# A change to a kernel

A Trainium2 kernel in raw Bass. Each change is traced through the code before it is run; then its result is given, and at the end why.

## The inputs

From the reference program:

~~~python
kernel_name = 'mk_seq_postln_d1_jaxref_r8_af30f6'
~~~

The reference program's inputs, by name, type and shape:

~~~text
L0_attn_x: float32 [2, 512, 256]
L0_attn_W_qkvz: float32 [256, 12288]
L0_attn_W_ba: float32 [256, 64]
L0_attn_conv_w: float32 [8192, 4]
L0_attn_dt_bias: float32 [32]
L0_attn_A_log: float32 [32]
L0_attn_norm_w: float32 [128]
L0_attn_W_out: float32 [4096, 256]
L0_ffn_Wr: float32 [256, 12]
L0_ffn_br: float32 [12]
L0_ffn_w1: float32 [12, 256, 640]
L0_ffn_b1: float32 [12, 640]
L0_ffn_w2: float32 [12, 640, 256]
L0_ffn_b2: float32 [12, 256]
L0_ffn_Wp1: float32 [256, 128]
L0_ffn_bp1: float32 [128]
L0_ffn_Wp2: float32 [128, 1]
L0_ffn_bp2: float32 [1]
~~~

## The kernel

This version passes the check below. Parts that the changes do not touch are left out, as marked.

~~~python
from contextlib import ExitStack
from dataclasses import dataclass
from typing import Callable
import concourse.bass as bass
from concourse import mybir
from concourse.alu_op_type import AluOpType as ALU
F32 = mybir.dt.float32
F16 = mybir.dt.float16
BF16 = mybir.dt.bfloat16
I32 = mybir.dt.int32
U32 = mybir.dt.uint32
ACT = mybir.ActivationFunctionType
AX = mybir.AxisListType.X
P = 128
B, S, H = 2, 512, 256
NK, NV, D = 16, 32, 128
R = NV // NK
HT = H // P
M = B * S // P
CH = S // P
U = M * R
TAPS = 4
# ... lines 23 to 26 left out
LNBETA, GAMMA, KAPPA, TOTAL, LOGG_HIGH, LOGG_LOW = range(GATES)
E, TOPK, I = 12, 3, 640
IT = I // P
HP = H // 2
PARTS = [(0, 0), (0, 1), (1, 0)]
SCALE = 64.0
# ... lines 33 to 95 left out
GATE_BANKS = (4, 2)
# ... lines 97 to 273 left out
def attention(nc, ins, y_tok, const, ones, ident16, zero, bank, sb, sem, experts):
# ... lines 275 to 297 left out
    Z = sb("Z", [P, U, P])
# ... lines 299 to 321 left out
    half = sb("half", [P, U])
# ... lines 323 to 330 left out
    xT = Z[:].rearrange("p u t -> p (u t)").rearrange("p (a t) -> p a t", a=HT)
# ... lines 332 to 336 left out
    ba_in, const_in, mask_in, gate_in, acc_in, wq_in, wz_in, wo_in = map(sem, (
        "ba_in", "const_in", "mask_in", "gate_in", "acc_in", "wq_in", "wz_in", "wo_in"))
    xT_in = [sem(f"xT_in{b}") for b in range(B)]
    x16_high, x16_low, made, gate_step = map(sem, ("x16_high", "x16_low", "made", "gate_step"))
    qkv_high, qkv_low, z_high, z_low, out_high, out_low = map(sem, (
        "qkv_high", "qkv_low", "z_high", "z_low", "out_high", "out_low"))
    tap_in = [sem(f"tap_in{par}") for par in range(2)]
    oT_in = [sem(f"oT_in{g}") for g in range(4)]
    full = {b: sem(f"bank{b}_full") for b in range(2, 8)}
    free = {b: sem(f"bank{b}_free") for b in range(2, 8)}
    proj_full, tap0_done, tap_done, silu_done, sq_done, rs_ready = map(sem, (
        "proj_full", "tap0_done", "tap_done", "silu_done", "sq_done", "rs_ready"))
    scaled, cleared = sem("scaled"), sem("cleared")
    zeroed, clear_rows = experts.zeroed, experts.clear_rows
    unit_ready = sem("unit_ready")
    ss_ready, rs_sum = sem("ss_ready"), sem("rs_sum")
    gc_ready, gl_ready, p_ready, aT_ready, aH_ready, aL_ready, res_high = map(sem, (
        "gc_ready", "gl_ready", "p_ready", "aT_ready", "aH_ready", "aL_ready", "res_high"))
    kd_ready, sq_out, sum_done, rso_ready, gated, oo_high, oo_low = map(sem, (
# ... lines 356 to 359 left out
        last = {}
# ... lines 361 to 395 left out
    def sync(sp):
# ... lines 397 to 421 left out
        def clear():
            sp.wait_ge(cleared, 1)
            for rows in clear_rows:
                sp.dma_start(rows, zero[:].unsqueeze(1).broadcast_to([P, rows.shape[1], P])).then_inc(zeroed, 16)
        xT_dram = ins["xT"].rearrange("(a p) t -> p a t", p=P)
        sp.dma_start(w_ba, ins["W_ba"].rearrange("(a p) n -> p a n", p=P)).then_inc(ba_in, 16)
        sp.dma_start(xT[:, :, columns(0)], xT_dram[:, :, columns(0)]).then_inc(xT_in[0], 16)
        load(0, 0, "qkv")
        sp.dma_start(xT[:, :, columns(1)], xT_dram[:, :, columns(1)]).then_inc(xT_in[1], 16)
# ... lines 431 to 455 left out
    def tensor(pe):
        mm, turn = nc.tensor.matmul, nc.tensor.transpose
# ... lines 458 to 464 left out
        def gate_rows(b):
            for m in range(b * CH, (b + 1) * CH):
                for a in range(HT):
                    last = mm(bank[:, GATE_BANKS[0], m * 64:(m + 1) * 64], xT[:, a, m * P:(m + 1) * P], w_ba[:, a, :],
                              start=(a == 0), stop=(a == HT - 1))
            return last
        def gate_rest():
            pe.wait_ge(xT_in[1], 16)
            gate_rows(1).then_inc(gate_step, 1)
# ... lines 474 to 542 left out
        def start(n, par, g):
            pe.wait_ge(aH_ready, 4 * n + g + 1)
            out = take(n, "st", g)
            for j in range(4):
                at = slice(j * P, (j + 1) * P)
# ... lines 548 to 582 left out
        def residual(n, par, g):
# ... lines 584 to 586 left out
            for j in range(4):
                u, at = 4 * g + j, slice(j * P, (j + 1) * P)
# ... lines 589 to 599 left out
        def finish_z(n, par, g):
            is_free(pe, n, ("res", g), ("once", g), taking=("Z", g))
            out = take(n, "Z", g)
            for j in range(4):
                u, at = 4 * g + j, slice(j * P, (j + 1) * P)
# ... lines 605 to 675 left out
    def scalar(act):
        do = nc.scalar.activation
        def high_x(b):
            act.wait_ge(xT_in[b], 16)
            do(x16[:, 0, :, b * S:(b + 1) * S], xT[:, :, b * S:(b + 1) * S], ACT.Copy).then_inc(x16_high, 1)
        def second_half():
            high_x(1)
        def gate_terms():
            act.wait_ge(gate_step, 5)
            do(gsc[:, 2:4], gsc[:, 2:4], ACT.Exp, scale=-1.0).then_inc(gate_step, 1)
# ... lines 686 to 688 left out
            do(gsc[:, 2:4], gsc[:, 2:4], ACT.Ln, bias=1.0).then_inc(gate_step, 1)
        def gate_powers():
            act.wait_ge(gate_step, 13)
            for which in (GAMMA, KAPPA, TOTAL):
                if which == KAPPA:
                    src = kappa_arg
                else:
                    src = bank[:, GATE_BANKS[which == GAMMA], 0:256].rearrange("p (n u) -> p n u", n=NK)
                do(gates[:, :, which].rearrange("p n m r -> p n (m r)"), src, ACT.Exp).then_inc(gate_step, 1)
        high_x(0)
        def split(n, par, which):
            if which == "qkv":
# ... lines 701 to 703 left out
                do(qkv16[:, 0], w_qkv[:], ACT.Copy, scale=SCALE).then_inc(qkv_high, 1)
            elif which == "z":
                act.wait_ge(wz_in, 16 * n + 16)
                is_full(act, n, ("z", 3, 1))
                do(z16[:, 0], w_z[:], ACT.Copy, scale=SCALE).then_inc(z_high, 1)
            else:
# ... lines 710 to 713 left out
                do(out16[:, 0], w_out[:], ACT.Copy, scale=normw[:, 0:1]).then_inc(out_high, 1)
# ... lines 715 to 730 left out
        def silu(n, par, t):
            i = TILES.index(t)
            act.wait_ge(tap_done, 12 * n + 3 * i + 3)
            if t:
                do(con[:, i % 2], con[:, i % 2], ACT.Silu, scale=1.0 / SCALE).then_inc(silu_done, 1)
# ... lines 736 to 764 left out
        def decays(n, par, g):
# ... lines 766 to 770 left out
            for j in range(4):
                m, r = 2 * g + j // 2, j % 2
                last = do(decay[:, g % 2, j // 2, r], at_bank("decay", g)[:, j * P:(j + 1) * P], ACT.Exp,
                          bias=gc[:, par, LNBETA, m, r:r + 1])
            freed(last, "decay", g)
        def high_part(n, par, g):
            act.wait_ge(unit_ready, 4 * n + g + 1)
            is_full(act, n, ("res", g, 1))
            do(aH[:, 4 * g:4 * g + 4], aT[:, g % 2], ACT.Copy).then_inc(aH_ready, 1)
# ... lines 780 to 782 left out
        def turn_level(n, par, lh):
# ... lines 784 to 786 left out
            src = at_bank("turn", lh).rearrange("p (q b) -> p q b", b=b)
# ... lines 788 to 790 left out
        def residual(n, par, g):
            is_full(act, n, ("res", g), ("Z", g, 1))
            do(res0[:, g], quads(at_bank("res", g)), ACT.Copy, scale=-1.0).then_inc(res_high, 1)
# ... lines 794 to 804 left out
        def qs(n, par, c):
# ... lines 806 to 808 left out
            for b in range(B):
                for r in range(R):
                    at = slice((b * R + r) * P, (b * R + r + 1) * P)
                    last = do(qss[:, c % 2, b, r], at_bank("qs", c)[:, at], ACT.Copy,
                              scale=gc[:, par, GAMMA, b * CH + c, r:r + 1])
            freed(last, "qs", c)
        def solve(n, par, c):
            is_full(act, n, ("solve", c), ("pdl", c - 1) if c else ("pdl", CH - 1, 1))
            freed(do(dl[:].rearrange("p b r d -> p (b r d)"), at_bank("solve", c), ACT.Copy,
                     scale=-1.0 if c else 1.0), "solve", c)
# ... lines 819 to 838 left out
        def weigh(n, par, g):
# ... lines 840 to 842 left out
            do(oo16[:, g, 0], oo[:, 4 * g:4 * g + 4], ACT.Copy).then_inc(oo_high, 1)
# ... lines 844 to 853 left out
    def vector(dve):
        tt, ts, stt = nc.vector.tensor_tensor, nc.vector.tensor_scalar, nc.vector.scalar_tensor_tensor
        nc.vector.memset(ones[:], 1.0).then_inc(made, 1)
        def low_x(b):
            dve.wait_ge(x16_high, b + 1)
            at = slice(b * S, (b + 1) * S)
            tt(x16[:, 1, :, at], xT[:, :, at], x16[:, 0, :, at], ALU.subtract).then_inc(x16_low, 1)
        def second_half():
# ... lines 862 to 870 left out
            ts(normw[:], normw[:], SCALE, None, ALU.mult).then_inc(scaled, 1)
        both = gsc.rearrange("p i m n r -> p (i m n r)")
        arg, soft = both[:, 0:512], both[:, 512:1024]
        def gate_terms():
# ... lines 875 to 878 left out
            ts(gsc[:, 0], rows[:, :, :, 0:R], -1.0, None, ALU.mult).then_inc(gate_step, 1)
            bias = dtA[:, 0].rearrange("p (n r) -> p n r", n=NK).unsqueeze(1).broadcast_to([P, M, NK, R])
            tt(gsc[:, 1], rows[:, :, :, R:2 * R], bias, ALU.add).then_inc(gate_step, 1)
            dve.wait_ge(gate_step, 4)
            stt(out=soft, in0=arg, scalar=-1.0, in1=arg, op0=ALU.mult, op1=ALU.max).then_inc(gate_step, 1)
            dve.wait_ge(gate_step, 8)
            stt(out=soft, in0=arg, scalar=0.0, in1=soft, op0=ALU.max, op1=ALU.add).then_inc(gate_step, 1)
            ts(dtA[:, 1], dtA[:, 1], -1.0, None, ALU.mult).then_inc(gate_step, 1)
# ... lines 887 to 892 left out
        def gate_args():
            dve.wait_ge(gate_step, 12)
            dve.wait_ge(made, 2)
            tt(kappa_arg, bank[:, GATE_BANKS[1], 256:512].rearrange("p (n u) -> p n u", n=NK),
               gates[:, :, LNBETA].rearrange("p n m r -> p n (m r)"), ALU.add).then_inc(gate_step, 1)
            logg16 = logg_half[:, 0:NK * U]
            nc.vector.tensor_copy(lower16[:], lower)
            ts(logg16, logg_all, -60000.0, None, ALU.max).then_inc(made, 1)
# ... lines 901 to 903 left out
            stt(out=gates[:, :, LOGG_LOW].rearrange("p n m r -> p n (m r)"),
                in0=logg_all.rearrange("p (n u) -> p n u", n=NK), scalar=-60000.0,
                in1=logg16.rearrange("p (n u) -> p n u", n=NK), op0=ALU.max, op1=ALU.subtract).then_inc(made, 1)
# ... lines 907 to 909 left out
        def split(n, par, which):
            if which == "qkv":
                dve.wait_ge(qkv_high, n + 1)
                stt(out=qkv16[:, 1], in0=w_qkv[:], scalar=SCALE, in1=qkv16[:, 0],
                    op0=ALU.mult, op1=ALU.subtract).then_inc(qkv_low, 1)
            elif which == "z":
                dve.wait_ge(z_high, n + 1)
                stt(out=z16[:, 1], in0=w_z[:], scalar=SCALE, in1=z16[:, 0],
                    op0=ALU.mult, op1=ALU.subtract).then_inc(z_low, 1)
            else:
# ... lines 920 to 922 left out
                stt(out=out16[:, 1], in0=w_out[:], scalar=normw[:, 0:1], in1=out16[:, 0],
                    op0=ALU.mult, op1=ALU.subtract).then_inc(out_low, 1)
        def tap(n, par, t):
            i = TILES.index(t)
            dve.wait_ge(tap0_done, 4 * n + i + 1)
            for k in range(1, TAPS):
# ... lines 929 to 931 left out
                stt(out=out, in0=bank[:, 0:B, 0:S - k], scalar=taps[:, par, t, TAPS - 1 - k:TAPS - k],
                    in1=out, op0=ALU.mult, op1=ALU.add).then_inc(tap_done, 1)
# ... lines 934 to 986 left out
        def ks(n, par, c):
            is_full(dve, n, ("ks", c))
            for b in range(B):
                for r in range(R):
                    m = b * CH + c
                    at = slice((b * R + r) * P, (b * R + r + 1) * P)
# ... lines 993 to 996 left out
        def su(n, par, c):
# ... lines 998 to 1000 left out
            else:
                is_full(dve, n, ("su", c), ("qs", c))
                for b in range(B):
                    for r in range(R):
                        at = slice((b * R + r) * P, (b * R + r + 1) * P)
# ... lines 1006 to 1018 left out
        def sum_squares(n, par, c):
# ... lines 1020 to 1022 left out
            nc.vector.tensor_reduce(sso[:].rearrange("p (b c r) -> p b c r", b=B, c=CH)[:, :, c], sqo[:, c % 2],
                                    AX, ALU.add).then_inc(sum_done, 1)
            if c == CH - 1:
                dve.wait_ge(sum_done, 5 * n + CH)
                s = sso[:].rearrange("p (m r) -> p m r", r=R)
                stt(out=s, in0=s, scalar=1.0 / P, in1=epsw[:, par].unsqueeze(2).broadcast_to([P, M, R]),
                    op0=ALU.mult, op1=ALU.add).then_inc(sum_done, 1)
# ... lines 1030 to 1055 left out
    def gpsimd(pool):
        tt = nc.gpsimd.tensor_tensor
        nc.gpsimd.memset(zero[:], 0.0).then_inc(cleared, 1)
        nc.gpsimd.memset(floor[:], P * EPS)
        nc.gpsimd.memset(half[:], -0.5).then_inc(rso_ready, 1)
        pool.wait_ge(rso_ready, 1)
        pool.wait_ge(const_in, 16)
        def norm(n, par, t):
            pool.wait_ge(ss_ready, n + 1)
            is_free(pool, n, ("tok", 0, 1), ("tok", 1, 1))
            tt(rs[:], ss[:], floor[:], ALU.add).then_inc(rs_sum, 1)
            pool.wait_ge(rs_sum, n + 1)
            tt(rs[:], rs[:], half[:, 0:M], ALU.pow).then_inc(rs_ready, 1)
# ... lines 1069 to 1076 left out
        def weights(n, par, g):
            is_free(pool, n, ("decay", g), ("kk", g))
            is_full(pool, n, ("pdl", 2 * (g % 2) + 1, 2))
            tt(pT[:, par, 4 * g:4 * g + 4].rearrange("p (m r) d -> p m r d", m=2),
               kkm[:, g % 2, :, 1].unsqueeze(2).broadcast_to([P, 2, R, P]), decay[:, g % 2], ALU.mult)\
                .then_inc(p_ready, 1)
# ... lines 1083 to 1087 left out
        def low_part(n, par, g):
            pool.wait_ge(aH_ready, 4 * n + g + 1)
            tt(aL[:, 4 * g:4 * g + 4], aT[:, g % 2], aH[:, 4 * g:4 * g + 4], ALU.subtract).then_inc(aL_ready, 1)
        def decayed_keys(n, par, c):
# ... lines 1092 to 1095 left out
            tt(kd[:, c % 2],
               k_tok[:, par].rearrange("p (b c) d -> p b c d", b=B)[:, :, c].unsqueeze(2)
               .broadcast_to([P, B, R, P]),
               gc[:, par, KAPPA].rearrange("p (b c) r -> p b c r", b=B)[:, :, c].unsqueeze(3)
               .broadcast_to([P, B, R, P]), ALU.mult).then_inc(kd_ready, 1)
        def low_outputs(n, par, g):
            pool.wait_ge(oo_high, 4 * n + g + 1)
            tt(oo16[:, g, 1], oo[:, 4 * g:4 * g + 4], oo16[:, g, 0], ALU.subtract).then_inc(oo_low, 1)
        def power(n, par, _):
# ... lines 1105 to 1107 left out
            tt(rso[:], sso[:], half[:], ALU.pow).then_inc(rso_ready, 1)
        run(pool, {"sq1": norm, "gl": decay_operand, "pT": weights, "unit": unit_part, "aL": low_part, "kd": decayed_keys,
                   "low": low_outputs, "power": power})
    return sync, tensor, scalar, vector, gpsimd
SPARSE = (TOPK * B * S + E * (P - 1)) // P
DYN = SPARSE - E
W = HT * I
IOTA, TOKEN = slice(0, P), slice(P, P + M)
ROW, SPARE = slice(P + M, P + M + 1), slice(P + M + 1, P + M + 2)
BOUND = slice(P + M + 2, P + 2 * M + 1)
# ... lines 1118 to 1127 stand in the diff
HIDDEN_BANK, PHI_BANK = 4, 5
@dataclass
class Experts:
    load_early: Callable
    load: Callable
    load_next: Callable
    load_late: Callable
    high: Callable
    low: Callable
# ... lines 1137 to 1144 left out
def feed_forward(nc, ins, y, const, ones, ident16, bank, out_dram, sb, sem):
    wts = sb("wts", [P, E, 2, 2, W], F16)
    spare_w = sb("spare_w", [P, 2 * W])
# ... lines 1148 to 1153 left out
    index = sb("index", [P, INDEX])
    b1p = sb("b1p", [P, E, IT])
    wr = sb("wr", [P, HT, E])
    br = sb("br", [P, E])
    before = sb("before", [P, E, E])
    b1e = sb("b1e", [E, I])
    b2 = sb("b2", [E, H])
    b2_16 = sb("b2_16", [E, 2, H], F16)
    wp2 = sb("wp2", [P, 1])
    bp1 = sb("bp1", [P, 1])
# ... lines 1164 to 1169 stand in the diff
    tile_f = sb("tile_f", [P, DYN])
    tile_i = sb("tile_i", [P, DYN], I32)
    gsh = sb("gsh", [P, SPARSE])
    sums = sb("sums", [P, 2, E])
    share = sb("share", [P, E])
    extra = sb("extra", [P, E])
    first_of = sb("first_of", [P, E])
    gidx = sb("gidx", [P, SPARSE], I32)
    sidx = sb("sidx", [P, SPARSE], I32)
    pooled = sb("pooled", [P, HT, B])
    pr1 = sb("pr1", [P, B])
    phi = sb("phi", [P, B])
    y_room = sb("y_room", [P, 2 * W])
    room = sb("room", [P, 2 * W])
    hot = sb("hot", [P, 4 * I])
    xg = sb("xg", [P, GB, 2 * H], F16)
    xT = sb("xT", [P, XB, 2 * HT, P], F16)
    osb = sb("osb", [P, OB, H])
# ... lines 1188 to 1195 left out
    sel16 = sb("sel16", [P, M, E], F16)
    slot_f = sb("slot_f", [P, TOPK, M])
    slot_i = sb("slot_i", [P, 3, TOPK, M], I32)
    low_k = sb("low_k", [P, TOPK, M])
    tile_k = sb("tile_k", [P, TOPK, M])
    hi_tile = sb("hi_tile", [E, DYN])
    gate16 = sb("gate16", [P, 2, M, E], F16)
    y16 = y_room[:, 0:M * H].bitcast(F16).rearrange("p (m c) -> p m c", m=M)
# ... lines 1204 to 1209 stand in the diff
    gated_b2 = y_room[:, 0:M * H].rearrange("p (m h) -> p m h", m=M)
    h32 = hot[:, 0:2 * I].rearrange("p (k i) -> p k i", k=2)
    h16 = hot[:, 2 * I:4 * I].bitcast(F16).rearrange("p (k w i) -> p k w i", k=2, w=2)
    low_hot = hot[:, 0:TOPK * M * P // 2].bitcast(F16).rearrange("p (k t) -> p k t", t=P)
    hi_hot = hot[:, TOPK * M * P // 2:TOPK * M * (P + SPARSE + 1) // 2].bitcast(F16)\
        .rearrange("p (k t) -> p k t", t=SPARSE + 1)[:, :, 0:SPARSE]
    ident, strict = const[:, 0], const[:, 1]
    y_dram = nc.dram_tensor("y_rows", (B * S, 2 * H), F16, kind="Internal").ap()
    sums_dram = [nc.dram_tensor(f"sum_rows{i}", (B * S + P, H), F32, kind="Internal").ap() for i in range(2)]
    clear_rows = [d.rearrange("(p k) (c h) -> p (k c) h", p=P, h=P) for d in sums_dram]
    zeroed = sem("zeroed")
    w_in = [sem(f"w_in{e}") for e in range(E)]
    wr_in, par_in, wp1_in, stored = map(sem, ("wr_in", "par_in", "wp1_in", "stored"))
    w_high, w_low = sem("w_high"), sem("w_low")
    norm_step, rstd_ready, y_ready, yT_full, yT_evac, y16_high, y16_low, y16_out = map(sem, (
        "norm_step", "rstd_ready", "y_ready", "yT_full", "yT_evac", "y16_high", "y16_low", "y16_out"))
    route, logits_full, chosen, placed, hot_low, hot_high, ids_full, slots = map(sem, (
        "route", "logits_full", "chosen", "placed", "hot_low", "hot_high", "ids_full", "slots"))
    chance, weight, weighed, shares_full, tile_known, bias_made = map(sem, (
        "chance", "weight", "weighed", "shares_full", "tile_known", "bias_made"))
    gate_parts, gT_full, gT_evac, b2_parts, b_full, b_evac, b1_full, b1_ready = map(sem, (
        "gate_parts", "gT_full", "gT_evac", "b2_parts", "b_full", "b_evac", "b1_full", "b1_ready"))
    gathered = [sem(f"gathered{i}") for i in range(GB)]
# ... lines 1233 to 1240 stand in the diff
    pool_full, pool_made, hidden_full, hidden_made, phi_full, phi_exp, phi_step, phi_made = map(sem, (
        "pool_full", "pool_made", "hidden_full", "hidden_made", "phi_full", "phi_exp", "phi_step", "phi_made"))
    def raw(e):
        if e >= E - 3:
            return (spare_w, y_room, room)[e - E + 3][:]
        return wts[:, e + 3].rearrange("p w k i -> p (w k i)").bitcast(F32)
    def norm_rows(dve, i, ms):
        for m in ms:
# ... lines 1249 to 1254 left out
        nc.vector.tensor_scalar(rstd[:, ms.start:ms.stop], mv[:, ms.start:ms.stop, 1], LN_EPS, None, ALU.add)\
            .then_inc(norm_step, 1)
    def norm_power(pool, i, ms):
        pool.wait_ge(norm_step, 4 * i + 4)
        at = slice(ms.start, ms.stop)
        nc.gpsimd.tensor_tensor(rstd[:, at], rstd[:, at], power[:, at], ALU.pow).then_inc(rstd_ready, 1)
    def norm_apply(dve, i, ms, done):
        dve.wait_ge(rstd_ready, i + 1)
        for m in ms:
            nc.vector.tensor_scalar(y[:, m], y[:, m], mv[:, m, 0:1], rstd[:, m:m + 1],
                                    ALU.subtract, ALU.mult).then_inc(done, 1)
    def rows_of(g):
        return range(2 * g, 2 * g + 2)
    def load_expert(eng, e):
        eng.dma_start(raw(e), ins["w"][e]).then_inc(w_in[e], 16)
# ... lines 1270 to 1272 left out
    def load(sp):
        sp.dma_start(wr[:], ins["Wr"].rearrange("(a p) e -> p a e", p=P)).then_inc(wr_in, 16)
        sp.dma_start(br[:], ins["br"].partition_broadcast(P)).then_inc(wr_in, 16)
        sp.dma_start(index[:], ins["index"]).then_inc(wr_in, 16)
        sp.dma_start(before[:], ins["before"].partition_broadcast(P)).then_inc(wr_in, 16)
        sp.dma_start(b1p[:], ins["b1p"]).then_inc(par_in, 16)
        sp.dma_start(b1e[:], ins["b1"]).then_inc(par_in, 16)
        sp.dma_start(b2[:], ins["b2"]).then_inc(par_in, 16)
        sp.dma_start(bp1[:], ins["bp1"].rearrange("(p a) -> p a", a=1)).then_inc(par_in, 16)
        sp.dma_start(bp2[:], ins["bp2"].partition_broadcast(P)).then_inc(par_in, 16)
        sp.dma_start(wp2[:], ins["Wp2"]).then_inc(par_in, 16)
    def load_next(act):
        for e in range(2, 5):
            load_expert(act, e)
# ... lines 1287 to 1301 stand in the diff
        norm_rows(dve, g, rows_of(g))
        if g:
            norm_apply(dve, g - 1, rows_of(g - 1), y_ready)
        if g == M // 2 - 1:
            norm_apply(dve, g, rows_of(g), y_ready)
            for k in range(4):
                dve.wait_ge(y16_high, k + 1)
                nc.vector.tensor_tensor(y16[:, 2 * k:2 * k + 2, H:2 * H], y[:, 2 * k:2 * k + 2],
                                        y16[:, 2 * k:2 * k + 2, 0:H], ALU.subtract).then_inc(y16_low, 1)
    def sync(sp):
# ... lines 1312 to 1321 left out
        for j in range(SPARSE):
            sp.wait_ge(gathered[j % GB], 16 * (j // GB) + 16)
            if j >= XB:
                sp.wait_ge(h_full, 2 * (j - XB + 1))
            sp.dma_start_transpose(out=xT[:, j % XB], in_=xg[:, j % GB]).then_inc(turned[j % XB], 16)
# ... lines 1327 to 1329 left out
        sp.wait_ge(added[0], 16 * ((SPARSE + 1) // 2))
        sp.wait_ge(added[1], 16 * (SPARSE // 2))
# ... lines 1332 to 1342 left out
    def tensor(pe):
        mm, turn = nc.tensor.matmul, nc.tensor.transpose
# ... lines 1345 to 1371 left out
        def tokens():
            for k in range(TOPK):
# ... lines 1374 to 1376 left out
                for m in range(M):
                    at = k * M + m
                    last = mm(bank[:, ID_BANK, 0:SPARSE], low_hot[:, at], hi_hot[:, at],
                              start=(at == 0), stop=(at == TOPK * M - 1))
# ... lines 1381 to 1385 left out
        def turn_gates(i):
            pe.wait_ge(gate_parts, 2)
            if i:
                pe.wait_ge(gT_evac, 1)
            for m in range(M):
                last = turn(bank[0:E, GATE_BANK].bitcast(F16)[:, m * P:(m + 1) * P], gate16[:, i, m, :], ident16[:])
            last.then_inc(gT_full, 1)
        def spread_biases():
            pe.wait_ge(tile_known, 2)
            pe.wait_ge(par_in, 96)
            pe.wait_ge(shares_full, 1)
            for t in range(IT):
                last = mm(bank[:, ROW_BANK, t * DYN:(t + 1) * DYN], b1e[:, t * P:(t + 1) * P], hi_tile[:], start=True, stop=True)
            last.then_inc(b1_full, 1)
        def biases(k):
            pe.wait_ge(gT_evac, 2)
            pe.wait_ge(b2_parts, 2)
            if k == 0:
                pe.wait_ge(b1_ready, 1)
            if k >= 2:
                pe.wait_ge(b_evac, k - 1)
            for j in range(2):
                m = 2 * k + j
                for i, (w, g) in enumerate(PARTS):
                    last = mm(bank[:, BIAS_BANKS[k % 2], j * H:(j + 1) * H], gT16[:, g, m * P:(m + 1) * P], b2_16[:, w],
                              start=(i == 0), stop=(i == len(PARTS) - 1))
            last.then_inc(b_full, 1)
        expert = {}
        def weights(j, which, w, at):
# ... lines 1415 to 1451 stand in the diff
            pe.wait_ge(joined, k + 1)
            for a in range(HT):
                for c in range(2 * half, 2 * half + 2):
                    last = mm(bank[:, POOL_BANKS[b][a], 0:1], facc[:, b * CH + c, a * P:(a + 1) * P],
                              ones[:, 0:1], start=(c == 0), stop=(c == CH - 1))
            if half:
                last.then_inc(pool_full, 1)
        def pool_hidden(b):
            pe.wait_ge(pool_made, b + 1)
            pe.wait_ge(wp1_in, 16)
            for a in range(HT):
                last = mm(bank[:, HIDDEN_BANK, b:b + 1], wp1[:, a], pooled[:, a, b:b + 1],
                          start=(a == 0), stop=(a == HT - 1))
# ... lines 1465 to 1470 left out
        turn_rows(1)
        logits(0)
        turn_rows(2)
        logits(1)
        turn_rows(3)
        logits(2)
        logits(3)
        places()
# ... lines 1479 to 1486 stand in the diff
            if j in extras:
                extras[j]()
        second(SPARSE - 1)
        for b in range(B):
            pool_rows(2 * b)
            pool_rows(2 * b + 1)
            pool_hidden(b)
            pool_phi(b)
    def scalar(act):
        do = nc.scalar.activation
        do(top[:, 0:1], ones[:, 0:1], ACT.Exp)
        weights = iter([(2, 1), (3, 0), (3, 1)])
        for g in range(4):
            act.wait_ge(y_ready, 2 * g + 2)
            do(y16[:, 2 * g:2 * g + 2, 0:H], y[:, 2 * g:2 * g + 2], ACT.Copy).then_inc(y16_high, 1)
            act.wait_ge(yT_full, g + 1)
            src = bank[:, TURN_BANKS[g % 2]].rearrange("p (a t) -> p a t", a=HT)
            do(yT[:, :, 2 * g * P:(2 * g + 2) * P], src, ACT.Copy).then_inc(yT_evac, 1)
            if g < 3:
                high(act, *next(weights))
# ... lines 1507 to 1509 left out
        act.wait_ge(par_in, 96)
        do(b2_16[:, 0], b2[:], ACT.Copy, scale=SCALE).then_inc(b2_parts, 1)
        act.wait_ge(weight, 1)
        do(ew[:], best[:, :, 0:TOPK], ACT.Exp).then_inc(weight, 1)
        high(act, 4, 0)
        high(act, 4, 1)
        high(act, 5, 0)
        def hidden(j):
            for half, ts in enumerate((PARTS_A, PARTS_B)):
# ... lines 1519 to 1532 stand in the diff
            if i == 0:
                low_done(act, E - 3, 1)
# ... lines 1535 to 1542 stand in the diff
                high(act, j + 6, 0)
        for b in range(B):
            act.wait_ge(hidden_full, b + 1)
            do(pr1[:, b:b + 1], bank[:, HIDDEN_BANK, b:b + 1], ACT.Relu, bias=bp1[:]).then_inc(hidden_made, 1)
            act.wait_ge(phi_full, b + 1)
            act.wait_ge(phi_step, 1)
            do(phi[:, b:b + 1], bank[:, PHI_BANK, b:b + 1], ACT.Exp, bias=bp2[:], scale=-1.0).then_inc(phi_exp, 1)
        act.wait_ge(means_made, 1)
        for m in range(CH):
            do(y[:, m], y[:, m], ACT.Identity, bias=means[:, m:m + 1]).then_inc(centred, 1)
        act.wait_ge(rstd_ready, 6)
        for m in range(CH):
            act.wait_ge(centred, m + 1)
            do(y[:, m], y[:, m], ACT.Copy, scale=rstd[:, m:m + 1]).then_inc(first_mixed, 1)
    def vector(dve):
        tt, ts, stt = nc.vector.tensor_tensor, nc.vector.tensor_scalar, nc.vector.scalar_tensor_tensor
        red = nc.vector.tensor_reduce
        copy = nc.vector.tensor_copy
        def per_expert(x):
            return x.unsqueeze(2).broadcast_to([P, M, E])
# ... lines 1563 to 1568 left out
        copy(strict16[:], strict).then_inc(consts_made, 1)
        copy(ones16[:], ones[:]).then_inc(consts_made, 1)
        copy(iota16[:], index[:, IOTA]).then_inc(consts_made, 1)
        dve.wait_ge(logits_full, 4)
        link(tt(logit[:], bank[:, LOGIT_BANK, 0:M * E].rearrange("p (m e) -> p m e", m=M),
                br[:].unsqueeze(1).broadcast_to([P, M, E]), ALU.add))
# ... lines 1575 to 1583 left out
        red(sel16[:], pick[:].rearrange("p k m e -> p m e k"), AX, ALU.max).then_inc(chosen, 1)
        tt(prob[:], logit[:], best[:, :, 0:1].broadcast_to([P, M, E]), ALU.subtract).then_inc(chance, 1)
        tt(ew[:], best[:, :, 0:TOPK], best[:, :, 0:1].broadcast_to([P, M, TOPK]), ALU.subtract).then_inc(chance, 1)
# ... lines 1587 to 1595 left out
        link(stt(out=sums[:, 0], in0=first_of[:], scalar=float(P), in1=index[:, EXTRA_SLOT], op0=ALU.mult, op1=ALU.add))
        dve.wait_ge(placed, 2)
        pos = bank[:, POS_BANK, 0:M * E].rearrange("p (m e) -> p m e", m=M)
        link(stt(out=weigh[:], in0=pos, scalar=float(P), in1=sums[:, 0].unsqueeze(1).broadcast_to([P, M, E]),
                 op0=ALU.is_ge, op1=ALU.mult))
        link(tt(weigh[:], weigh[:], pos, ALU.add))
        link(tt(weigh[:], weigh[:], index[:, FIRST_SLOT].unsqueeze(1).broadcast_to([P, M, E]), ALU.add))
        link(tt(prod[:], pick[:], weigh[:].unsqueeze(1).broadcast_to([P, TOPK, M, E]), ALU.mult))
        link(red(slot_f[:], prod[:], AX, ALU.add))
        link(copy(slot_i[:, 0], slot_f[:]))
        ts(slot_i[:, 1], slot_i[:, 0], 7, None, ALU.arith_shift_right)
        link(ts(slot_i[:, 2], slot_i[:, 0], P - 1, None, ALU.bitwise_and))
        copy(tile_k[:], slot_i[:, 1])
        link(copy(low_k[:], slot_i[:, 2]))
        for k in range(TOPK):
            for m in range(M):
                last = ts(hi_hot[:, k * M + m], iota16[:, 0:SPARSE], tile_k[:, k, m:m + 1], index[:, TOKEN][:, m:m + 1],
                          ALU.is_equal, ALU.mult)
        last.then_inc(hot_high, 1)
        for k in range(TOPK):
            for m in range(M):
                last = ts(low_hot[:, k * M + m], iota16[:], low_k[:, k, m:m + 1], None, ALU.is_equal)
            last.then_inc(hot_low, 1)
        dve.wait_ge(ids_full, 1)
        tokens = bank[:, ID_BANK, 0:SPARSE]
        ts(gidx[:], tokens, -1.0, 0.0, ALU.add, ALU.max).then_inc(slots, 1)
        link(ts(gsh[:], tokens, 0.0, index[:, SPARE], ALU.is_equal, ALU.mult))
        stt(out=sidx[:], in0=tokens, scalar=-1.0, in1=gsh[:], op0=ALU.add, op1=ALU.add).then_inc(slots, 1)
        dve.wait_ge(chance, 4)
        link(red(top[:], prob[:], AX, ALU.add))
        link(nc.vector.reciprocal(rtop[:], top[:]))
        link(tt(ew[:], ew[:], rtop[:].unsqueeze(2).broadcast_to([P, M, TOPK]), ALU.mult))
        tt(best[:, :, 0:TOPK], ew[:], ew[:, :, 0:1].broadcast_to([P, M, TOPK]), ALU.subtract).then_inc(weight, 1)
        low(dve, 1, 1)
        dve.wait_ge(weight, 2)
        link(red(rtop[:], ew[:], AX, ALU.add))
        link(nc.vector.reciprocal(rtop[:], rtop[:]))
# ... lines 1633 to 1638 stand in the diff
        link(red(sums[:, 0], bank[:, COUNT_BANK, 2 * P:2 * P + M * E].rearrange("p (m e) -> p e m", m=M), AX, ALU.add))
# ... lines 1640 to 1645 stand in the diff
            ends = prod[:].rearrange("p k m e -> p (k m e)")[:, 0:DYN * E].rearrange("p (j e) -> p j e", e=E)
            link(tt(ends, extra[:].unsqueeze(1).broadcast_to([P, DYN, E]),
                    index[:, IOTA][:, 0:DYN].unsqueeze(2).broadcast_to([P, DYN, E]), ALU.is_le))
            link(red(tile_f[:], ends, AX, ALU.add))
            link(ts(tile_f[:], tile_f[:], float(E - 1), None, ALU.min))
            copy(tile_i[:], tile_f[:]).then_inc(tile_known, 1)
            mine = pick[:].rearrange("p k m e -> p (k m e)")[:, 0:DYN * E].rearrange("p (j e) -> p j e", e=E)
            link(tt(mine, tile_f[:].unsqueeze(2).broadcast_to([P, DYN, E]),
                    index[:, IOTA][:, 0:E].unsqueeze(1).broadcast_to([P, DYN, E]), ALU.is_equal))
            link(tt(mine, mine, share[:].unsqueeze(1).broadcast_to([P, DYN, E]), ALU.mult))
            link(red(gsh[:, E:SPARSE], mine, AX, ALU.add))
# ... lines 1657 to 1663 stand in the diff
            ts(gate16[:, 0], weigh[:], SCALE, None, ALU.mult).then_inc(gate_parts, 1)
            dve.wait_ge(gate_parts, 1)
            stt(out=gate16[:, 1], in0=weigh[:], scalar=SCALE, in1=gate16[:, 0], op0=ALU.mult, op1=ALU.subtract)\
                .then_inc(gate_parts, 1)
            dve.wait_ge(b2_parts, 1)
# ... lines 1669 to 1698 stand in the diff
        todo = todo[2:]
        for j in range(SPARSE):
            hidden(j)
            if j:
                scaled_rows(j - 1)
            for x in todo[0:2]:
                low(dve, *x)
            todo = todo[2:]
            if j in extras:
                extras[j]()
        scaled_rows(SPARSE - 1)
        low_done(dve, E - 3, 1)
        dve.wait_ge(par_in, 96)
        tt(wp2w, ones[:], wp2[:].broadcast_to([P, P]), ALU.mult)
        ts(bp2[:], bp2[:], -1.0, None, ALU.mult).then_inc(phi_step, 1)
        def join(g):
            dve.wait_ge(back[g], 32)
            at = slice(2 * g, 2 * g + 2)
            link(tt(facc[:, at], facc[:, at], facc2[:, at], ALU.add))
            tt(facc[:, at], facc[:, at], gated_b2[:, at], ALU.add).then_inc(joined, 1)
# ... lines 1719 to 1725 stand in the diff
            dve.wait_ge(phi_exp, b + 1)
            ts(f, f, 1.0, None, ALU.add).then_inc(phi_step, 1)
            dve.wait_ge(phi_step, 3 * b + 2)
            nc.vector.reciprocal(f, f).then_inc(phi_step, 1)
# ... lines 1730 to 1736 stand in the diff
                stt(out=y[:, m], in0=facc[:, m], scalar=phi[:, m // CH:m // CH + 1], in1=y[:, m],
                    op0=ALU.mult, op1=ALU.add).then_inc(summed, 1)
            dve.wait_ge(summed, ms.stop)
        join(0)
        join(1)
        join(2)
        pool_mean(0)
        join(3)
# ... lines 1745 to 1750 left out
        ts(means[:], mv[:, 0:CH, 0], -1.0, None, ALU.mult).then_inc(means_made, 1)
# ... lines 1752 to 1758 left out
    def gpsimd(pool):
        nc.gpsimd.memset(power[:], -0.5).then_inc(power_made, 1)
        pool.wait_ge(power_made, 1)
        by_row = bass.IndirectOffsetOnAxis
        def gather(j):
            if j >= GB:
                pool.wait_ge(turned[(j - GB) % XB], 16 * ((j - GB) // XB) + 16)
            nc.gpsimd.indirect_dma_start(out=xg[:, j % GB], out_offset=None, in_=y_dram,
                                         in_offset=by_row(ap=gidx[:, j:j + 1].bitcast(U32), axis=0)).then_inc(gathered[j % GB], 16)
        def scatter(j):
            pool.wait_ge(o_evac, j + 1)
# ... lines 1770 to 1773 left out
            nc.gpsimd.indirect_dma_start(out=sums_dram[j % 2], out_offset=by_row(ap=sidx[:, j:j + 1].bitcast(U32), axis=0),
                                         in_=osb[:, j % OB], in_offset=None, compute_op=ALU.add).then_inc(added[j % 2], 16)
# ... lines 1776 to 1790 left out
def program(nc, ins, out):
    with ExitStack() as ctx:
# ... lines 1793 to 1797 left out
        bank = ctx.enter_context(nc.psum_tensor("bank", [P, 8, 512], F32))
        def sem(name):
# ... lines 1800 to 1802 left out
        with ExitStack() as stack:
            experts = feed_forward(nc, ins, y, const, ones, ident16, bank, out, buffers(stack), sem)
        with ExitStack() as stack:
            sync, tensor, scalar, vector, gpsimd = attention(nc, ins, y, const, ones, ident16, zero, bank, buffers(stack), sem, experts)
# ... lines 1807 to 1827 left out
def constants():
# ... lines 1829 to 1837 left out
    index = np.zeros((P, INDEX), np.float32)
# ... lines 1839 to 1846 left out
def kernel(**inputs):
# ... lines 1848 to 1855 left out
    tiles = [conv_w[0:NK * P].reshape(NK, 1, P, TAPS), conv_w[NK * P:2 * NK * P].reshape(NK, 1, P, TAPS),
# ... lines 1857 to 1876 left out
~~~

## The check

Each version is built for the chip and then run in the instruction-level simulator with its race detector on. The run must end, and the outputs must be finite and agree with the reference within bounds. A version can fail by a data race, a semaphore race, a deadlock, NaN or inf, wrong values, a read of memory that it has not written, or a refusal by the build. The simulator fills memory that was never written with NaN and refuses most reads of bytes that still belong to an earlier tile.

## Change 1, to the kernel above

~~~diff
--- before.py
+++ after.py
@@ -1118,10 +1118,11 @@
 FIRST_SLOT, EXTRA_SLOT = slice(P + 2 * M + 1, P + 2 * M + 1 + E), slice(P + 2 * M + 1 + E, P + 2 * M + 1 + 2 * E)
 INDEX = P + 2 * M + 1 + 2 * E
 GB, XB, OB = 4, 8, 4
-PARTS_A, PARTS_B = range(0, 3), range(3, IT)
+PARTS_A, PARTS_B = range(0, 2), range(2, IT)
 LOGIT_BANK, POS_BANK, COUNT_BANK, ID_BANK = 3, 5, 4, 6
 TURN_BANKS = (0, 1)
 H_BANKS = ((0, 1), (2, 3))
+WIDE_BANKS = (0, 3)
 O_BANKS = (6, 7)
 GATE_BANK, BIAS_BANKS, ROW_BANK = 5, (4, 5), 4
 POOL_BANKS = ((0, 1), (2, 3))
@@ -1164,6 +1165,7 @@
     bp2 = sb("bp2", [P, 1])
     strict16 = sb("strict16", [P, P], F16)
     ones16 = sb("ones16", [P, P], F16)
+    b1s = sb("b1s", [P, E, IT])
     b1d = sb("b1d", [P, IT, DYN])
     top = sb("top", [P, M])
     rtop = sb("rtop", [P, M])
@@ -1204,6 +1206,7 @@
     gT16 = spare_w[0:E, 0:B * S].bitcast(F16).rearrange("p (w t) -> p w t", w=2)
     wp1 = spare_w[:, B * S:B * S + HT * HP].rearrange("p (a e) -> p a e", a=HT)
     wp2w = spare_w[:, B * S + HT * HP:B * S + HT * HP + P]
+    rows2 = wts[:].rearrange("p e w k i -> p e w (k i)")
     yT = room[:, 0:HT * B * S].rearrange("p (a t) -> p a t", a=HT)
     facc = room[:, 0:M * H].rearrange("p (m h) -> p m h", m=M)
     facc2 = xT[:].rearrange("p k a t -> p (k a t)").bitcast(F32)[:, 0:M * H].rearrange("p (m h) -> p m h", m=M)
@@ -1233,8 +1236,8 @@
     turned = [sem(f"turned{i}") for i in range(XB)]
     added = [sem(f"added{i}") for i in range(2)]
     back = [sem(f"back{g}") for g in range(4)]
-    h_full, h_evac, h_high, h_low, o_full, o_evac = map(sem, (
-        "h_full", "h_evac", "h_high", "h_low", "o_full", "o_evac"))
+    h_full, h_evac, h_sum, h_high, h_low, o_full, o_evac = map(sem, (
+        "h_full", "h_evac", "h_sum", "h_high", "h_low", "o_full", "o_evac"))
     consts_made, power_made, share_made = map(sem, ("consts_made", "power_made", "share_made"))
     joined, summed, mixed, first_mixed, means_made, centred = map(sem, (
         "joined", "summed", "mixed", "first_mixed", "means_made", "centred"))
@@ -1287,15 +1290,21 @@
     def load_late(sp):
         for e in range(5, 7):
             load_expert(sp, e)
+    def part(e, w, low):
+        if w:
+            return wts[:, e, 1].rearrange("p w k -> p (w k)").rearrange("p (t w h) -> p t w h", t=IT, w=2)[:, :, low]
+        return wts[:, e, 0, low].rearrange("p (t h) -> p t h", t=IT)
+    def raw_part(e, w):
+        return raw(e)[:, w * W:(w + 1) * W].rearrange("p (t h) -> p t h", t=IT)
     def high(act, e, w):
         act.wait_ge(w_in[e], 16)
         if e >= 3:
             low_done(act, e - 3, w)
-        nc.scalar.activation(wts[:, e, w, 0], raw(e)[:, w * W:(w + 1) * W], ACT.Copy, scale=SCALE).then_inc(w_high, 1)
+        nc.scalar.activation(part(e, w, 0), raw_part(e, w), ACT.Copy, scale=SCALE).then_inc(w_high, 1)
     def low(dve, e, w):
         dve.wait_ge(w_high, 2 * e + w + 1)
-        nc.vector.scalar_tensor_tensor(out=wts[:, e, w, 1], in0=raw(e)[:, w * W:(w + 1) * W], scalar=SCALE,
-                                       in1=wts[:, e, w, 0], op0=ALU.mult, op1=ALU.subtract).then_inc(w_low, 1)
+        nc.vector.scalar_tensor_tensor(out=part(e, w, 1), in0=raw_part(e, w), scalar=SCALE,
+                                       in1=part(e, w, 0), op0=ALU.mult, op1=ALU.subtract).then_inc(w_low, 1)
     def low_done(eng, e, w):
         eng.wait_ge(w_low, 2 * e + w + 1)
     def normalise(dve, g):
@@ -1415,37 +1424,55 @@
             if j < E:
                 return wts[:, j, which, w, at]
             return wts[:, bass.ds(expert[j], 1), which, w, at].rearrange("p e i -> p (e i)")
+        def both_rows(j, at):
+            return rows2[:, bass.ds(expert[j], 1), 1, at].rearrange("p e i -> p (e i)")
         def first(j):
             if j < E:
                 low_done(pe, j, 0)
             if j == E:
                 pe.wait_ge(tile_known, 1)
+                pe.wait_ge(b1_ready, 1)
+            if j == E + 1:
+                pe.wait_ge(b_evac, 4)
             if j >= E:
                 expert[j] = pe.value_load(tile_i[0:1, j - E:j - E + 1], min_val=0, max_val=E - 1)
             pe.wait_ge(turned[j % XB], 16 * (j // XB) + 16)
+            if j == E:
+                pe.wait_ge(h_evac, 2 * E)
+            x = xT[:, j % XB].rearrange("p (x a) t -> p a x t", x=2)
             for half, ts in enumerate((PARTS_A, PARTS_B)):
                 if j >= 2:
-                    pe.wait_ge(h_evac, 2 * (j - 2) + half + 1)
-                out = bank[:, H_BANKS[j % 2][half]]
+                    pe.wait_ge(h_evac if j < E + 2 else h_sum, 2 * (j - 2) + half + 1 - (0 if j < E + 2 else 2 * E))
                 for i, t in enumerate(ts):
                     for a in range(HT):
-                        for k, (w, x) in enumerate(PARTS):
-                            last = mm(out[:, i * P:(i + 1) * P], weights(j, 0, w, slice(a * I + t * P, a * I + (t + 1) * P)),
-                                      xT[:, j % XB, x * HT + a], start=(a == k == 0),
-                                      stop=(a == HT - 1 and k == len(PARTS) - 1))
+                        at = slice(a * I + t * P, a * I + (t + 1) * P)
+                        if j < E:
+                            for k, (w, part) in enumerate(PARTS):
+                                last = mm(bank[:, H_BANKS[j % 2][half], i * P:(i + 1) * P], weights(j, 0, w, at), x[:, a, part],
+                                          start=(a == k == 0), stop=(a == HT - 1 and k == len(PARTS) - 1))
+                            continue
+                        both = bank[:, WIDE_BANKS[j % 2] + t // 2, 2 * P * (t % 2):2 * P * (t % 2 + 1)]
+                        mm(both, weights(j, 0, 0, at), x[:, a], start=(a == 0), stop=False)
+                        last = mm(both[:, 0:P], weights(j, 0, 1, at), x[:, a, 0], start=False, stop=(a == HT - 1))
                 last.then_inc(h_full, 1)
         def second(j):
             if j < E:
                 low_done(pe, j, 1)
             if j >= 2:
                 pe.wait_ge(o_evac, j - 1)
+            out = bank[:, O_BANKS[j % 2]]
             for t in range(IT):
                 if t in (0, PARTS_B[0]):
                     pe.wait_ge(h_low, 2 * j + (1 if t == 0 else 2))
-                for k, (h, w) in enumerate(PARTS):
-                    last = mm(bank[:, O_BANKS[j % 2], 0:H], h16[:, j % 2, h, t * P:(t + 1) * P],
-                              weights(j, 1, w, slice(t * H, (t + 1) * H)), start=(t == k == 0),
-                              stop=(t == IT - 1 and k == len(PARTS) - 1))
+                at = slice(2 * t * H, 2 * (t + 1) * H)
+                hi, lo = (h16[:, j % 2, k, t * P:(t + 1) * P] for k in range(2))
+                if j < E:
+                    mm(out[:, 0:H], hi, rows2[:, j, 1, at.start:at.start + H], start=(t == 0), stop=False)
+                    mm(out[:, 0:H], hi, rows2[:, j, 1, at.start + H:at.stop], start=False, stop=False)
+                    last = mm(out[:, 0:H], lo, rows2[:, j, 1, at.start:at.start + H], start=False, stop=(t == IT - 1))
+                    continue
+                mm(out, hi, both_rows(j, at), start=(t == 0), stop=False)
+                last = mm(out[:, 0:H], lo, both_rows(j, slice(at.start, at.start + H)), start=False, stop=(t == IT - 1))
             last.then_inc(o_full, 1)
         def pool_rows(k):
             b, half = divmod(k, 2)
@@ -1479,8 +1506,8 @@
         tokens()
         gate_sums()
         first(0)
-        extras = {6: spread_biases, 8: lambda: turn_gates(0), 9: lambda: turn_gates(1),
-                  **{11 + k: (lambda k=k: biases(k)) for k in range(4)}}
+        extras = {5: spread_biases, 7: lambda: turn_gates(0), 8: lambda: turn_gates(1),
+                  **{9 + k: (lambda k=k: biases(k)) for k in range(4)}}
         for j in range(1, SPARSE):
             first(j)
             second(j - 1)
@@ -1519,14 +1546,19 @@
                 act.wait_ge(h_full, 2 * j + half + 1)
                 if j == 0 and half == 0:
                     act.wait_ge(ids_full, 1)
+                    act.wait_ge(share_made, 2)
                 if j >= 2:
                     act.wait_ge(h_low, 2 * (j - 2) + half + 1)
                 if j == E:
                     act.wait_ge(b1_ready, 1)
+                    act.wait_ge(share_made, 3)
                 for i, t in enumerate(ts):
-                    bias = b1p[:, j, t:t + 1] if j < E else b1d[:, t, j - E:j - E + 1]
-                    last = do(h32[:, j % 2, t * P:(t + 1) * P], bank[:, H_BANKS[j % 2][half], i * P:(i + 1) * P], ACT.Relu,
-                              bias=bias, scale=1.0 / SCALE)
+                    if j < E:
+                        src, kind, bias = bank[:, H_BANKS[j % 2][half], i * P:(i + 1) * P], ACT.Relu, b1s[:, j, t:t + 1]
+                    else:
+                        src = bank[:, WIDE_BANKS[j % 2] + t // 2, 2 * P * (t % 2):2 * P * (t % 2) + P]
+                        kind, bias = ACT.Identity, b1d[:, t, j - E:j - E + 1]
+                    last = do(h32[:, j % 2, t * P:(t + 1) * P], src, kind, bias=bias, scale=gsh[:, j:j + 1])
                 last.then_inc(h_evac, 1)
         def gate_rows(i):
             act.wait_ge(gT_full, i + 1)
@@ -1535,8 +1567,8 @@
             do(gT16[:, i], bank[0:E, GATE_BANK].bitcast(F16), ACT.Copy).then_inc(gT_evac, 1)
         for j in range(SPARSE):
             hidden(j)
-            if j in (9, 10):
-                gate_rows(j - 9)
+            if j in (8, 9):
+                gate_rows(j - 8)
             if j + 5 < E:
                 high(act, j + 5, 1)
             if j + 6 < E:
@@ -1633,6 +1665,7 @@
         link(tt(ew[:], ew[:], rtop[:].unsqueeze(2).broadcast_to([P, M, TOPK]), ALU.mult))
         link(tt(prod[:], pick[:], ew[:].rearrange("p m k -> p k m").unsqueeze(3).broadcast_to([P, TOPK, M, E]), ALU.mult))
         red(weigh[:], prod[:].rearrange("p k m e -> p m e k"), AX, ALU.add).then_inc(weighed, 1)
+        dve.wait_ge(par_in, 96)
         low(dve, 2, 0)
         dve.wait_ge(shares_full, 1)
         dve.wait_ge(slots, 2)
@@ -1640,6 +1673,7 @@
         link(ts(sums[:, 1], counts, 1.0, None, ALU.max))
         link(nc.vector.reciprocal(sums[:, 1], sums[:, 1]))
         link(tt(share[:], sums[:, 0], sums[:, 1], ALU.mult))
+        tt(b1s[:], b1p[:], share[:].unsqueeze(2).broadcast_to([P, E, IT]), ALU.mult).then_inc(share_made, 1)
         ts(gsh[:, 0:E], share[:], 1.0 / SCALE, None, ALU.mult).then_inc(share_made, 1)
         def tiles():
             link(tt(extra[:], first_of[:], extra[:], ALU.add))
@@ -1657,7 +1691,9 @@
             ts(gsh[:, E:SPARSE], gsh[:, E:SPARSE], 1.0 / SCALE, None, ALU.mult).then_inc(share_made, 1)
         def spread():
             dve.wait_ge(tile_known, 1)
-            ts(hi_tile[:], tile_f[0:E], index[0:E, ROW], None, ALU.is_equal).then_inc(tile_known, 1)
+            dve.wait_ge(share_made, 3)
+            stt(out=hi_tile[:], in0=tile_f[0:E], scalar=index[0:E, ROW], in1=gsh[0:E, E:SPARSE], op0=ALU.is_equal, op1=ALU.mult)\
+                .then_inc(tile_known, 1)
         def gate_parts_of():
             dve.wait_ge(par_in, 96)
             link(tt(weigh[:], sel16[:], share[:].unsqueeze(1).broadcast_to([P, M, E]), ALU.mult))
@@ -1669,30 +1705,47 @@
             stt(out=b2_16[:, 1], in0=b2[:], scalar=SCALE, in1=b2_16[:, 0], op0=ALU.mult, op1=ALU.subtract).then_inc(b2_parts, 1)
         def biases_in():
             dve.wait_ge(b1_full, 1)
-            copy(b1d[:].rearrange("p t j -> p (t j)"), bank[:, ROW_BANK, 0:IT * DYN]).then_inc(b1_ready, 1)
+            ts(b1d[:].rearrange("p t j -> p (t j)"), bank[:, ROW_BANK, 0:IT * DYN], SCALE, None, ALU.mult).then_inc(b1_ready, 1)
         def bias_rows(k):
             dve.wait_ge(b_full, k + 1)
             ts(gated_b2[:, 2 * k:2 * k + 2].rearrange("p m h -> p (m h)"), bank[:, BIAS_BANKS[k % 2]],
-               1.0 / (SCALE * SCALE), None, ALU.mult).then_inc(b_evac, 1)
+               1.0 / SCALE, None, ALU.mult).then_inc(b_evac, 1)
         def hidden(j):
-            for half, (c, d) in enumerate(((0, 3 * P), (3 * P, I))):
+            for half, (c, d) in enumerate(((0, 2 * P), (2 * P, I))):
                 dve.wait_ge(h_evac, 2 * j + half + 1)
                 if half == 0 and j >= 2:
                     dve.wait_ge(o_full, j - 1)
-                copy(h16[:, j % 2, 0, c:d], h32[:, j % 2, c:d]).then_inc(h_high, 1)
-            for half, (c, d) in enumerate(((0, 3 * P), (3 * P, I))):
+                h = h32[:, j % 2, c:d]
+                if j < E:
+                    copy(h16[:, j % 2, 0, c:d], h).then_inc(h_high, 1)
+                    continue
+                b = WIDE_BANKS[j % 2]
+                rest = bank[:, b:b + 3].rearrange("p b c -> p (b c)").rearrange("p (t x c) -> p t x c", x=2, c=P)
+                stt(out=h.rearrange("p (t c) -> p t c", c=P), in0=rest[:, c // P:d // P, 1], scalar=gsh[:, j:j + 1],
+                    in1=h.rearrange("p (t c) -> p t c", c=P), op0=ALU.mult, op1=ALU.add).then_inc(h_sum, 1)
+            for half, (c, d) in enumerate(((0, 2 * P), (2 * P, I))):
+                h = h32[:, j % 2, c:d]
+                if j >= E:
+                    dve.wait_ge(h_sum, 2 * (j - E) + half + 1)
+                    ts(h16[:, j % 2, 0, c:d], h, 0.0, None, ALU.max).then_inc(h_high, 1)
+            for half, (c, d) in enumerate(((0, 2 * P), (2 * P, I))):
+                h = h32[:, j % 2, c:d]
                 dve.wait_ge(h_high, 2 * j + half + 1)
-                tt(h16[:, j % 2, 1, c:d], h32[:, j % 2, c:d], h16[:, j % 2, 0, c:d], ALU.subtract).then_inc(h_low, 1)
+                if j < E:
+                    tt(h16[:, j % 2, 1, c:d], h, h16[:, j % 2, 0, c:d], ALU.subtract).then_inc(h_low, 1)
+                else:
+                    stt(out=h16[:, j % 2, 1, c:d], in0=h, scalar=0.0, in1=h16[:, j % 2, 0, c:d], op0=ALU.max, op1=ALU.subtract)\
+                        .then_inc(h_low, 1)
         def scaled_rows(j):
             dve.wait_ge(o_full, j + 1)
             if j >= OB:
                 dve.wait_ge(added[j % 2], 16 * ((j - OB) // 2 + 1))
-            if j == 0:
-                dve.wait_ge(share_made, 1)
-            if j == E:
-                dve.wait_ge(share_made, 2)
-            ts(osb[:, j % OB], bank[:, O_BANKS[j % 2], 0:H], gsh[:, j:j + 1], None, ALU.mult).then_inc(o_evac, 1)
-        extras = {3: tiles, 4: spread, 6: gate_parts_of, 7: biases_in, **{12 + k: (lambda k=k: bias_rows(k)) for k in range(4)}}
+            out = bank[:, O_BANKS[j % 2]]
+            if j < E:
+                copy(osb[:, j % OB], out[:, 0:H]).then_inc(o_evac, 1)
+            else:
+                red(osb[:, j % OB], out.rearrange("p (w h) -> p h w", w=2), AX, ALU.add).then_inc(o_evac, 1)
+        extras = {2: tiles, 3: spread, 5: gate_parts_of, 6: biases_in, **{9 + k: (lambda k=k: bias_rows(k)) for k in range(4)}}
         todo = [(e, w) for e in range(2, E) for w in range(2)][1:]
         for x in todo[0:2]:
             low(dve, *x)
@@ -1719,7 +1772,7 @@
         def pool_mean(b):
             dve.wait_ge(pool_full, b + 1)
             for a in range(HT):
-                last = ts(pooled[:, a, b:b + 1], bank[:, POOL_BANKS[b][a], 0:1], 1.0 / S, None, ALU.mult)
+                last = ts(pooled[:, a, b:b + 1], bank[:, POOL_BANKS[b][a], 0:1], 1.0 / (S * SCALE), None, ALU.mult)
             last.then_inc(pool_made, 1)
         def early_exit(b):
             f = phi[:, b:b + 1]
@@ -1730,7 +1783,7 @@
             dve.wait_ge(phi_step, 3 * b + 3)
             ts(f, f, 0.7, -0.8, ALU.is_gt, ALU.mult).then_inc(phi_step, 1)
             dve.wait_ge(phi_step, 3 * b + 4)
-            ts(f, f, 1.0, None, ALU.add).then_inc(phi_made, 1)
+            ts(f, f, 1.0, 1.0 / SCALE, ALU.add, ALU.mult).then_inc(phi_made, 1)
             dve.wait_ge(phi_made, b + 1)
         def mix(ms):
             for m in ms:
~~~

### Trace

1. Hunks in order.
- `PARTS_A/B` become t 0-1 and t 2-4; new `WIDE_BANKS = (0, 3)`.
- New SBUF tile `b1s` [P,12,5]; new view `rows2` of `wts`; new semaphore `h_sum`.
- `part`/`raw_part`: for w=1, high and low halves interleave per t in `wts`.
- PE `first`: for j>=E=12 it writes 256-column pairs into banks 0-2 (even j) or 3-5 (odd j); new waits `b1_ready`, `b_evac`, `h_evac`, `h_sum`. `second`: full bank 6/7 for j>=12.
- PE extras move to 5, 7, 8, 9-12; `gate_rows` to j 8, 9.
- ACT `hidden`: scale `gsh`, bias `b1s`/`b1d`, waits on `share_made`.
- DVE: writes `b1s`, scaled `hi_tile`, `b1d`, new `hidden`, `scaled_rows`, extras 2, 3, 5, 6, 9-12; scale constants.

2. Numbers: SPARSE = (3072+1524)//128 = 35, DYN = 23, W = 1280, IT = 5.

3. Wide banks, PE against itself. Even j: t0, t1 in bank 0 (columns 0-255, 256-511), t2, t3 in bank 1, t4 in bank 2. Odd j: banks 3, 4, 5. Half 0 is one bank and half 1 the other two, so no bank spans both halves. The group of t0 ends before t1's `start` clears the bank's bits, which leaves data intact. Inside a group, a=0 `start` writes 256 columns, later matmuls add. `second` for j>=12 does the same over 512 columns, one bank.

4. Does `first(12)` overwrite unread hidden data? It writes banks 0, 1, 2; bank 2 held j=11 half 0. `pe.wait_ge(h_evac, 2 * E)` = 24 covers both ACT halves of j=11. `first(13)` writes bank 3 (j=11 half 1), waits `h_evac` 23, 24, already met. For j=14 half 0 the wait is `h_sum` >= 24+0+1-24 = 1, which is DVE's stt for j=12 half 0, itself after `h_evac` 25. For j=34 half 1: 64+2-24 = 42, j=32 half 1 (2*20+2). These waits hold.

5. ACT and DVE both read the wide banks. DVE reads half h after `h_evac` 2j+h+1. While DVE reads bank 0 (half 0), ACT reads banks 1-2 and PE may write 1-2 or 3-5: different banks. `rest[:, 0:2, 1]` stays in bank b, `rest[:, 2:5, 1]` in b+1, b+2. The stt has one PSUM tensor input, which is legal.

6. Banks 4 and 5 against the bias work. PE order: `first(12)`, `second(11)`, `biases(3)` (bank 5), `first(13)`. `first(13)` waits `b_evac` 4, given by DVE `bias_rows(3)` at j=12, which needs `b_full` 4 from `biases(3)`, issued earlier on PE; no cycle. `biases(1)` writes bank 5 after `gT_evac` 2. `gate_rows(1)` comes after ACT `hidden(9)`; `biases(0)` waits for it after `first(9)` has been issued, so `h_full` 20 arrives. `biases(0)` writes bank 4 after `b1_ready`. After the loop `pool_rows` writes banks 0-3 behind `joined`, which follows all scatters; `pool_hidden` writes bank 4 later still.

7. Bank 4 early. `spread_biases` overwrites bank 4 after `tile_known` 2, a DVE increment after the DVE reads of COUNT_BANK. `turn_gates(0)` writes bank 5 after `gate_parts` 2 (DVE j=5). No cycle: `spread` at DVE j=3 precedes PE j=5; `biases_in` at DVE j=6 needs only PE j=5.

8. `share_made` counts. Increments, all on DVE: `b1s` (1), `gsh[:, 0:E]` (2), `gsh[:, E:]` in `tiles` (3). ACT waits 2 at j=0 and 3 at j=12; `spread` waits 3 before reading `gsh[0:E, E:SPARSE]`. Can ACT's wait for 2 hang? DVE passes `low(dve, 2, 0)` first, needing `w_high` 5; ACT issues (2,1), (3,0), (3,1), (4,0), (4,1), (5,0) before `hidden(0)`. `high(4,0)` needs `low(1,0)`, `high(4,1)` needs `low(1,1)`, `high(5,0)` needs `low(2,0)`, all issued on DVE before the share lines; `low(1,0)` is in omitted lines. `shares_full` comes from `gate_sums`, issued before `first(0)`. The wait is met.

9. `b1s` reads `b1p` behind the added `dve.wait_ge(par_in, 96)` (six DMAs) and `share` behind `link`. `gsh` reuse: the earlier stt for `sidx` reads `gsh`, and `dve.wait_ge(slots, 2)` precedes the overwrite. DVE's `scalar=gsh[:, j:j + 1]` for j>=12 follows the wait in `spread`, so dropping the two waits in `scaled_rows` costs nothing; that function no longer reads `gsh`.

10. `h32` in place for j>=12. ACT writes, DVE adds after `h_evac`, then `h_sum` >= 2(j-12)+half+1 guards the max, then `h_high` >= 2j+half+1 guards the low part; `h_high` still grows two per j. ACT rewrites the slot after `h_low` of j-2. `h16` rewrite waits `o_full` j-1, placed in the first loop and so ahead of the second. Sound.

11. ACT rewriting `h32`, and `low_hot`/`hi_hot` aliasing `hot`: `ids_full` wait is kept.

12. Interleaved `wts` against `raw(e)`. `raw(e)` aliases `wts[:, e+3]` as 2560 fp32; its half w covers exactly the bytes of `wts[:, e+3, w]` (2560 fp16). `part(e,1,·)` stays within `wts[:, e, 1]`, so `low_done(act, e - 3, w)` still guards it. Does `low(e,w)` overwrite unread raw bytes? It follows `high(e,w)`, which waited. High and low writes now interleave in 256-element runs but are ordered by `w_high`. Per t, `rows2[..., 1, 512t:512t+512]` is [high 256 | low 256], matching `second`. W1 layout is unchanged in bytes.

13. `x` view. `xT[:, s]` is [P,4,P] with index x*HT+a; `p (x a) t -> p a x t` gives `x[:, a]` as [P,2,128] with step 256. Output columns 0-127 get W_hi·x_hi + W_lo·x_hi, 128-255 W_hi·x_lo. ACT takes the first, DVE adds the second. A 3-D moving operand against a 2-D output, and a register-offset moving operand of 512 columns, depend on builder checks not printed; the old `second` already indexed its moving operand by `bass.ds`, only narrower, and 512 is the stated maximum.

14. Scales. Static: relu(gsh·64·xW + b1·share) = share·relu(xW+b1), valid as share >= 0. Dynamic: `hi_tile` = onehot·share/64, times 64 in `biases_in` gives b1·share; relu is applied by the max. `gsh[0:E]` by partition requires share equal on all partitions, which the ones-matmul counts suggest; those lines are omitted. The output is 64·share·h·W2. `gated_b2`: 64·64/64 = 64×. `pooled` divides by S·64, `phi` by 64. The old result was gsh·64·out = share·out, so all agree. The chain in `early_exit` keeps its counts.

15. `red(osb, "p (w h) -> p h w")` sums columns h and 256+h in fp32 from PSUM, after `o_full`; all 512 columns were written for j>=12. PE reuses the bank after `o_evac` j-1. Bank 6 at j=0 against ID_BANK reads: `second(0)` follows `h_low`, later on DVE than `slots` 2.

16. Extras moved earlier: `tiles` at j=2 needs only earlier DVE results; `gate_parts_of` at j=5 waits `b2_parts` 1, issued before ACT's loop. `gated_b2` aliases `y_room` = raw(10): `bias_rows(0)` at j=9 must follow `low(10,·)`. After slicing, todo starts at (3,1) for j=0: pairs (3,1),(4,0) … j=6 gives (9,1),(10,0), j=7 (10,1),(11,0). `bias_rows(0)` writes bytes 0-2047 read by `low(10,0)`, a same-engine write after read; it waits `b_full`, but PE's `low_done(pe, 10, 0)` comes only at `first(10)`, after `biases(0)`. ACT closes it: no `high` waits for `low(10)`, so not directly. In-order issue on DVE with many later waits in between is what remains; `dve.wait_ge(h_high, …)` at j=8, 9 waits on later DVE instructions, which implies the earlier reads finished if same-engine completion is counted in order. `gT16` over raw(9) is guarded by `low_done(act, E - 3, 1)`.

17. Weighing. Banks, counts and scales close. The riskiest access is `bias_rows(0)` over `y_room`, ordered only by DVE self-waits on later instructions; next come the strided matmul operand and bank 5 at `first(13)`, closed by `pe.wait_ge(b_evac, 4)`. The forecast is a pass.

Verdict before the run: it passes the check (chance of passing: 66 in 100).

### Result

The version passed the check. It also gave the right result on a Trainium2 chip.

## Why change 1 passed

A near version deadlocked:

~~~text
DeadlockException: Deadlock detected!
simulate(): machine quiescent with 5 timeline(s) still parked — deadlock:
  Core 0: PE waits for DVE, DVE waits for ACT, ACT waits for PE.
  Core 0: PE is stuck at I-15320 (TensorLoad, kernel.py:1438): b_evac (Sem146) is 3 and must be >= 4. DVE I-28153 (TensorScalarPtr, kernel.py:1711) would add 1, but comes 9 instructions after I-28137, where DVE is stuck.
  Core 0: DVE is stuck at I-28137 (EventSemaphore, just before kernel.py:1724): h_evac (Sem168) is 26 and must be >= 27. ACT I-23951 (Activation, kernel.py:1561) would add 1, but comes 2 instructions after I-23949, where ACT is stuck; 43 more instructions would add to it.
[cut]
~~~

From that version to this one:

~~~diff
--- before.py
+++ after.py
@@ -1438,6 +1438,6 @@
                 expert[j] = pe.value_load(tile_i[0:1, j - E:j - E + 1], min_val=0, max_val=E - 1)
             pe.wait_ge(turned[j % XB], 16 * (j // XB) + 16)
-            if E <= j < E + 2:
-                pe.wait_ge(h_evac, 2 * j)
+            if j == E:
+                pe.wait_ge(h_evac, 2 * E)
             x = xT[:, j % XB].rearrange("p (x a) t -> p a x t", x=2)
             for half, ts in enumerate((PARTS_A, PARTS_B)):
@@ -1746,5 +1746,5 @@
             else:
                 red(osb[:, j % OB], out.rearrange("p (w h) -> p h w", w=2), AX, ALU.add).then_inc(o_evac, 1)
-        extras = {2: tiles, 3: spread, 5: gate_parts_of, 6: biases_in, **{10 + k: (lambda k=k: bias_rows(k)) for k in range(4)}}
+        extras = {2: tiles, 3: spread, 5: gate_parts_of, 6: biases_in, **{9 + k: (lambda k=k: bias_rows(k)) for k in range(4)}}
         todo = [(e, w) for e in range(2, E) for w in range(2)][1:]
         for x in todo[0:2]:
~~~

The tightest place is banks 4 and 5. `first(13)` is the first odd wide trip and writes banks 3-5, while `BIAS_BANKS` = (4, 5) hold `biases(2)` and `biases(3)` until DVE has read them. `pe.wait_ge(b_evac, 4)` at `j == E + 1` orders this, but only if DVE issues `bias_rows(3)` before anything that needs `first(13)`.

The rule comes from the code: each engine passes its waits in program order. With `9 + k`, `bias_rows(3)` follows DVE's `hidden(12)` and `scaled_rows(11)`. It needs `b_full` 4 from `biases(3)`, which PE issues just before `first(13)` and whose only wait not already passed for `biases(0)` is `b_evac` 2, raised at j=10.

With `10 + k`, `bias_rows(3)` stands behind DVE's `hidden(13)`. That waits for `h_evac` 2·13+1 = 27, ACT's `hidden(13)` waits for `h_full` 27, and only `first(13)` raises it. The message shows this cycle: PE at I-15320 has `b_evac` 3 and needs 4; DVE at I-28137 has `h_evac` 26 and needs 27; the missing `b_evac` increment, I-28153, lies 9 instructions behind DVE's wait. Three calls, at j=10, 11, 12, give the 3. The other differing line is not in the cycle: at j=13 it asked for `h_evac` 26, which the message shows as reached. The kernel before the change had `12 + k` safely, since its `first` used banks 0-3 only and had no `b_evac` wait.

The trace in hindsight. Step 6 decided it: `bias_rows(3)` at j=12 precedes anything needing `first(13)`.

Step 16, "ACT closes it", does not hold through `w_low`: no printed ACT wait on `w_low` reaches `low(10,0)` (`w_low` 21); `low_done(act, E - 3, 1)` reaches 20. Step 17, "only by DVE self-waits", is false: `biases(0)` also waits `b1_ready`, raised at j=6 after `low(10,0)`, and passes it on through `b_full`. Both routes rest on later DVE instructions; the race detector accepted this.

The build accepted step 13's strided and 512-column operands; the values bear out step 14. Steps 6 (`joined`), 8 (`low(1,0)`) and 14 (`share` equal across partitions) rested on left-out lines.

To carry over. When a change adds a wait on a PSUM evacuation count at a fixed loop trip, find the trip at which the other engine issues the last increment. Check that nothing ahead of it in that engine's program needs the waiting trip's own output.
